# A change to a kernel

A Trainium2 kernel in raw Bass. Each change is traced through the code before it is run; then its result is given, and at the end why.

## The inputs

From the reference program:

~~~python
kernel_name = 'mk_gnn_ffn_d2_gnn_r32_1cc710'
~~~

The reference program's inputs, by name, type and shape:

~~~text
x: float32 [3125, 256]
src: int32 [50000]
dst: int32 [50000]
edge_weight: float32 [50000]
L0_gnn_weight: float32 [256, 256]
L0_gnn_bias: float32 [256]
L0_ffn_W_gat: float32 [256, 16]
L0_ffn_att_src: float32 [4, 4]
L0_ffn_att_dst: float32 [4, 4]
L0_ffn_b_gat: float32 [16]
L0_ffn_ln_gamma: float32 [16]
L0_ffn_ln_beta: float32 [16]
L0_ffn_W1: float32 [4, 256, 512]
L0_ffn_b1: float32 [4, 512]
L0_ffn_W2: float32 [4, 512, 256]
L0_ffn_b2: float32 [4, 256]
L0_ffn_edge_index: int32 [2, 32768]
L1_gnn_W1: float32 [256, 256]
L1_gnn_as1: float32 [4, 64]
L1_gnn_ad1: float32 [4, 64]
L1_gnn_b1: float32 [256]
L1_gnn_W2: float32 [256, 256]
L1_gnn_as2: float32 [4, 64]
L1_gnn_ad2: float32 [4, 64]
L1_gnn_b2: float32 [256]
L1_gnn_WN: float32 [256, 256]
L1_gnn_asN: float32 [4, 64]
L1_gnn_adN: float32 [4, 64]
L1_gnn_bN: float32 [256]
L1_ffn_Wr: float32 [256, 8]
L1_ffn_br: float32 [8]
L1_ffn_W1: float32 [8, 256, 512]
L1_ffn_b1: float32 [8, 512]
L1_ffn_W2: float32 [8, 512, 256]
L1_ffn_b2: float32 [8, 256]
L1_ffn_gamma: float32 [256]
L1_ffn_beta: float32 [256]
~~~

## The kernel

This version passes the check below. Parts that the changes do not touch are left out, as marked.

~~~python
from contextlib import ExitStack
import concourse.bass as bass
from concourse import mybir
P = 128
N = 3125
D = 256
E = 50000
EG = 32768
NT = (N + P - 1) // P
LAST = N - (NT - 1) * P
F = 512
WORK = 17476
PERM = 5
ALONE = 5
COPIES = 4
GN = 5
HEADS = 4
QD = 4
GROUP = 32
DB = 32
STEP = 2.0 ** 50
NS = 4 * NT
# ... lines 23 to 30 left out
AX = mybir.AxisListType
# ... lines 32 to 34 left out
I32 = mybir.dt.int32
# ... lines 36 to 41 left out
class Chain:
    def __init__(self, eng, sem):
        self.eng, self.sem, self.n, self.base, self.i, self.per = eng, sem, 0, 0, None, 0
    def enter(self, i, per):
        self.i, self.per, self.base, self.n = i, per, self.base + self.n, 0
    def leave(self, trips):
        assert self.n == self.per, (self.n, self.per)
        self.i, self.base, self.n = None, self.base + self.per * trips, 0
    def next(self, ins):
        ins.then_inc(self.sem, 1)
        self.n += 1
        at = self.base + self.n
        self.eng.wait_ge(self.sem, at if self.i is None else self.i * self.per + at)
def setup(nc, block, m, x_in):
    made, zeroed, iotas = m.sem("const_made"), m.sem("x_zeroed"), m.sem("iota_made")
    steps, prefixed = m.sem("setup_steps"), m.sem("setup_prefixed")
# ... lines 58 to 102 left out
    for k, at, n in blocks:
        ins = nc.tensor.transpose(m.psum[1][0:n, k * P:(k + 1) * P], hi[:, at:at + n], m.ident[:, :])
    ins.then_inc(turned, 1)
    for g in range(groups):
        hots = m.rank_hot[g % 2]
# ... lines 108 to 126 left out
    width = len(blocks) * P
    keys = m.rank_keys[:, 0:width]
    ps_before, ps_total, ps_own = m.psum[0][:, 0:NT], m.psum[0][:, 64:64 + NT], m.psum[0][:, 128:128 + NT]
    total, add, total_i = small
    def mark(g, b):
        ins = nc.vector.tensor_scalar(m.rank_hot[g % 2][:, b, 0:width], keys, float(g * NT + b), None, ALU.is_equal)
# ... lines 133 to 136 left out
    for k, at, n in blocks:
        ins = nc.vector.tensor_copy(keys[0:n, k * P:(k + 1) * P], m.psum[1][0:n, k * P:(k + 1) * P])
    chain.next(ins)
    for slot in slots:
        ins = nc.vector.memset(slot, 0.0)
# ... lines 142 to 144 left out
        at = slice(g * NT, (g + 1) * NT)
# ... lines 146 to 174 left out
    loaded, cleared, rec_filled = (m.sem(f"{name}_{s}") for s in ("loaded", "cleared", "recfilled"))
    steps, spans, spanned, passed, brought = (m.sem(f"{name}_{s}") for s in ("steps", "spans", "spanned", "passed", "brought"))
    keyed, turned, hot, owned, ends, sums, counted, taken = (
        m.sem(f"{name}_{s}") for s in ("keyed", "turned", "hot", "owned", "ends", "sums", "counted", "taken"))
    key, hi, val = m.sort_key[:, 0:fc], m.sort_hi[:, 0:fc], m.sort_val[:, 0:fc]
    w, lo_i, place = m.sort_w[:, 0:fc], m.sort_lo[:, 0:fc], m.sort_place[:, 0:fc]
    small = m.sort_small
    own, total, nchunk, cend, add = (small[:, k, 0:NT] for k in range(5))
    total_i = m.sort_small_i[:, :]
    slots = m.sort_hi2[:, 0:fc], m.sort_row_f[:, 0:fc]
    span, ps_span = m.fine_span, m.psum[1][:, 0:P]
    past, ps_bucket = m.work[0:NT, 0:ncol], m.psum[2][:, 0:ncol]
# ... lines 187 to 217 left out
        chain = Chain(dve, steps)
# ... lines 219 to 247 left out
    def __init__(self, m, name, key, val, key_in, val_in):
        self.loaded, self.cleared = m.sem(f"{name}_loaded"), m.sem(f"{name}_cleared")
        self.edges = key_in.shape[0]
        self.fc = columns_for(self.edges)
        self.key, self.val = key[:, 0:self.fc], val[:, 0:self.fc]
        self.parts = (self.key, key_in), (self.val, val_in)
# ... lines 254 to 267 left out
    steps, spans, spanned, hots, summed = (m.sem(f"{name}_{s}") for s in ("steps", "spans", "spanned", "hots", "summed"))
    keyed, turned_in, hot, owned, ends, sums, counted, taken = (
        m.sem(f"{name}_{s}") for s in ("keyed", "turnedin", "hot", "owned", "ends", "sums", "counted", "taken"))
    key, hi, val = keys.key, m.sort_hi[:, 0:fc], keys.val
    lo_i, place, slot = m.sort_lo[:, 0:fc], m.sort_place[:, 0:fc], m.sort_w[:, 0:fc]
    row, valid = m.sort_row[:, 0:fc], m.sort_hi2[:, 0:fc]
    small = m.fine_small
    own, nchunk, cend = small[:, 0, :], small[:, 1, :], small[:, 2, :]
    total, add = (small[:, 3 + k, 0:NT] for k in range(2))
    total_i = m.fine_small_i[:, 0:NT]
    slots = slot, m.sort_row_f[:, 0:fc]
# ... lines 279 to 293 left out
        chain = Chain(dve, steps)
# ... lines 295 to 304 left out
        to_row, to_col, high, low = (record[:, k, :] for k in range(4))
# ... lines 306 to 323 left out
        last = cend[:, NS - 1:NS]
# ... lines 325 to 333 left out
    return sum(1 for g in range(f + 1) if scaled_by_act(g))
def turn_edges(nc, block, m, name, record, rec):
    built, scaled, moved, steps = (m.sem(f"{name}_{s}") for s in ("built", "scaled", "moved", "steps"))
    ps = [m.psum[k][:, 0:NCS] for k in range(3)]
    ring = m.turned_ring
    RS = len(ring)
# ... lines 340 to 365 left out
        chain = Chain(dve, steps)
# ... lines 367 to 379 left out
    to_row, to_col, high, low = (record[:, k, :] for k in range(4))
    ps = [m.psum[6][:, 0:ncol], m.psum[7][:, 0:ncol]]
    col_hot = [m.perm_col[s][:, 0:ncol] for s in range(PERM)]
    row_hot = m.perm_row
# ... lines 384 to 430 left out
def merge_edges(nc, block, m, name, edges, rec_dram, rec, index, ranked, unpack):
    ncol = NCS
    steps, back = m.sem(f"{name}_steps"), m.sem(f"{name}_back")
    parts = m.work[:, 0:COPIES * 3 * ncol].rearrange("p (k c) -> p k c", k=COPIES)
    @block.sync
    def _(sp):
        sp.wait_ge(ranked, 1)
        for k in range(COPIES):
            sp.wait_ge(m.scatter_sent[k], 16 * ((columns_for(edges) - TURNED) // COPIES))
            sp.dma_start(parts[:, k, :], rec_dram[k][0:P * ncol, :].rearrange("(p c) k -> p (c k)", p=P)).then_inc(back, 16)
    @block.vector
    def _(dve):
        chain = Chain(dve, steps)
        unpack(dve)
        dve.wait_ge(back, 16 * COPIES)
        nc.vector.tensor_tensor(parts[:, 0, :], parts[:, 0, :], parts[:, 1, :], ALU.add)
        chain.next(nc.vector.tensor_tensor(parts[:, 2, :], parts[:, 2, :], parts[:, 3, :], ALU.add))
        chain.next(nc.vector.tensor_tensor(rec, rec, parts[:, 0, :], ALU.add))
        chain.next(nc.vector.tensor_tensor(rec, rec, parts[:, 2, :], ALU.add))
        low = rec.rearrange("p (c k) -> p c k", k=3)[:, :, 0]
# ... lines 451 to 457 stand in the diff
        self.m, self.src, self.dst = m, src, dst
    def sums(self, nc, chain, g):
        at = slice(g * GN, (g + 1) * GN)
        chain.next(nc.vector.tensor_reduce(self.mean[:, at], self.src[:, at, :], AX.X, ALU.add))
        nc.vector.tensor_scalar(self.mean[:, at], self.mean[:, at], -1.0 / D, None, ALU.mult).then_inc(self.summed, 1)
    def squares(self, nc, act, g):
# ... lines 464 to 470 stand in the diff
        nc.scalar.activation(self.std[:, at], self.var[:, at], ACT.Sqrt, scale=1.0 / D, bias=self.m.eps[:, 0:1]).then_inc(self.squared, 1)
    def scale(self, nc, dve, chain, g):
        at = slice(g * GN, (g + 1) * GN)
        dve.wait_ge(self.squared, g + 1)
        chain.next(nc.vector.reciprocal(self.std[:, at], self.std[:, at]))
        for t in range(g * GN, (g + 1) * GN):
            ins = nc.vector.tensor_scalar(self.dst[:, t, :], self.src[:, t, :], self.mean[:, t:t + 1], self.std[:, t:t + 1], ALU.add, ALU.mult)
        ins.then_inc(self.done, 1)
def norm_rows(nc, block, m, norm, loaded=None):
# ... lines 480 to 482 left out
        chain = Chain(dve, norm.steps)
# ... lines 484 to 495 left out
class Weights:
    def __init__(self, m, name, w_in, src_in, dst_in, bias_in):
        self.m, self.ins = m, (w_in, src_in, dst_in, bias_in)
        self.loaded, self.steps = m.sem(f"{name}_loaded"), m.sem(f"{name}_steps")
    def load(self, sp):
        m = self.m
        w_in, src_in, dst_in, bias_in = self.ins
        sp.dma_start(m.next_w[:, :, 0:D], w_in.rearrange("(k p) n -> p k n", p=P)).then_inc(self.loaded, 16)
# ... lines 504 to 506 left out
    def fold(self, nc, dve):
        m = self.m
        chain = Chain(dve, self.steps)
        dve.wait_ge(self.loaded, 64)
        for k in range(2):
# ... lines 512 to 518 stand in the diff
    w1 = dh + 1 if att else dh
    hw = HEADS * w1
    rw = hw + HEADS if att else width
    loaded, turned, copied, made, taken, stored, steps = (
        m.sem(f"{name}_{s}") for s in ("loaded", "turned", "copied", "made", "taken", "stored", "steps"))
    if att:
        folded, atted, at_taken = (m.sem(f"{name}_{s}") for s in ("folded", "atted", "attaken"))
    POOLED, COPIED = 7, 6
    if prior is not None:
        scaled, moved, placed, kept, after = (m.sem(f"{name}_{s}") for s in ("scaled", "moved", "placed", "kept", "settled"))
    if norm is not None:
        after = norm.done
    sums = m.acc[:, :, :].rearrange("p t d -> p (t d)")[:, 0:NS * (dh + 1)].rearrange("p (s w) -> p s w", s=NS)
    def places(g):
# ... lines 533 to 542 left out
    rows = m.acc
    xt = m.slot_xt
# ... lines 545 to 569 left out
    def _(act):
        def keep_ends(g):
            last = min(4 * g + 4, NT)
            act.wait_ge(atted, last)
            n = (last - 4 * g) * P
            nc.scalar.copy(m.at_rows[0:2 * HEADS, g * 4 * P:g * 4 * P + n], ps_a[g % 2][:, 0:n]).then_inc(at_taken, 1)
        def copies(g, half):
            act.wait_ge(scaled, g + 1)
            at = POOLED + half * (COPIED // 2)
            for out, part in places(g)[at:at + COPIED // 2]:
                ins = nc.scalar.copy(out, part)
# ... lines 581 to 592 stand in the diff
                act.wait_ge(made, t - XS + 1)
            if prior == 1:
                nc.scalar.activation(turned_tile(t), ps_t[t % TB], ACT.Relu).then_inc(copied, 1)
            else:
# ... lines 597 to 602 stand in the diff
            for g in range(NT // 4 - 1, (NT + 3) // 4):
                keep_ends(g)
    @block.tensor
    def _(pe):
        def turn(t):
            if t >= TB:
                pe.wait_ge(copied, t - TB + 1)
            if after is not None:
                pe.wait_ge(after, t // GN + 1)
# ... lines 612 to 649 left out
    def _(dve):
        chain = Chain(dve, steps)
        def divide(g):
            of = slice(4 * GN * g, 4 * GN * (g + 1))
# ... lines 654 to 662 left out
        def join(g):
            tiles = slice(GN * g, GN * (g + 1))
# ... lines 665 to 678 left out
        def take(t):
# ... lines 680 to 689 left out
            nc.vector.tensor_copy(rows[:, t, rows_ends], ps_h[t % TB][:, width:n_w]).then_inc(taken, 1)
        def ones_for(tiles):
            nc.vector.memset(rows[:, tiles, 0:hw].rearrange("p t (h w) -> p t h w", h=HEADS)[:, :, :, dh], 1.0)
        if prior is None:
            if att:
                ones_for(slice(0, NT))
                if not early:
# ... lines 697 to 707 stand in the diff
            divide(0)
            keep(0)
            divide(1)
# ... lines 711 to 722 left out
def sum_edges(nc, block, m, name, table, rec, index, bucket, bias_in, graphs):
    hot, summed, taken, biased, built, scaled, moved, steps, loaded, unpacked = (
        m.sem(f"{name}_{s}") for s in ("hot", "summed", "taken", "biased", "built", "scaled", "moved", "steps", "loaded", "unpacked"))
    own = columns_for(EG)
    fc = LATER + own
    row_hot = m.perm_row
    def of(g):
# ... lines 730 to 733 left out
    def due(c):
        n, per = fc, ready - behind - 1 - between
        return max(0, min(n, max(min(c * n // per, LATER), (c - between) * n // per)))
    f = m.sums
    RS, PS = len(f.rows), len(f.hot)
    landed = [m.dma_sem(f"{name}_landed{s}") for s in range(RS)]
# ... lines 740 to 762 left out
        chain = Chain(dve, steps)
# ... lines 764 to 828 left out
def attend_edges(nc, block, m, name, width, table, at_dram, nch, lows, rows_in, bucket, own_hot, starts, trip_count, weights=None, expert=None):
    dh = width // HEADS
    w1 = dh + 1
    hw = HEADS * w1
    rw = hw + HEADS
    U = GROUP // (2 * QD)
    PD = 2 * QD
    s_ = lambda n: m.sem(f"{name}_{n}")
    passed, staged, fenced, masked, turned, reduced, lifted, leaked, top, exped, shrunk, turned2, evacd, summed, taken, steps, acc_in, at_in, tabled, ready = (
        s_(n) for n in ("passed", "staged", "fenced", "masked", "turned", "reduced", "lifted", "leaked", "top", "exped", "shrunk", "turned2", "evacd", "summed", "taken", "steps",
                        "accin", "atin", "tabled", "ready"))
    landed = [m.dma_sem(f"{name}_landed{s}") for s in range(U)]
    f = m.flash
    rows = f.narrow_rows if width < D else [f.rows[s][:, :, 0:rw] for s in range(U)]
    acc = m.acc[:, :, :].rearrange("p t d -> p (t d)")[:, 0:NS * w1].rearrange("p (s w) -> p s w", s=NS)
    flat = m.psum_all[:, :, :].rearrange("p b n -> p (b n)")
# ... lines 845 to 850 left out
    reset = f.reset[:, 0:2 * nch]
    running = f.running
    dst, fifth_dst = f.dst[:, 0:nch], f.fifth_dst[:, 0:nch]
# ... lines 854 to 867 left out
        def gather(w, k, first=False):
# ... lines 869 to 911 left out
        def body(w, k, turn, last=None):
# ... lines 913 to 999 left out
        def body(w, k, last=None):
# ... lines 1001 to 1045 left out
        def body(w, k, last=None):
# ... lines 1047 to 1052 left out
        at = f.at[0:NS, :, :].rearrange("p q d -> p (q d)")
# ... lines 1054 to 1067 left out
    acc = m.acc[:, :, :].rearrange("p t d -> p (t d)")[:, 0:NS * (dh + 1)].rearrange("p (s w) -> p s w", s=NS)
# ... lines 1069 to 1072 left out
    pairs = [(acc[DB * h:DB * (h + 1), :, :].rearrange("p (t j) w -> p t j w", j=4)[:, :, j, 0:dh], h, j) for h in range(HEADS) for j in range(4)]
# ... lines 1074 to 1077 left out
    steps, scaled, moved, copied, placed, joined, based, turned, out, summed = (
        m.sem(f"{name}_{s}") for s in ("steps", "scaled", "moved", "copied", "placed", "joined", "based", "turned", "out", "summed"))
# ... lines 1080 to 1084 left out
    sums = m.acc[:, :, :].rearrange("p t d -> p (t d)")[:, 0:NS * (dh + 1)].rearrange("p (s w) -> p s w", s=NS)
# ... lines 1086 to 1356 left out
def experts(nc, block, m, name, ne, out, turned, norm, end):
# ... lines 1358 to 1402 left out
    def _(act):
        def gelu(e, i, s):
            for f in range(KF):
                act.wait_ge(hidden, i * KF + (e * trips * KF + f + 1))
                act.wait_ge(made, i * GN + (e * NT + 1))
                nc.scalar.activation(ht[s][:, f, :].rearrange("p (a n) -> p a n", a=2), ps_h[f % 2], ACT.Gelu,
                                     bias=m.b1[e % 2][:, f:f + 1]).then_inc(gelud, 1)
# ... lines 1410 to 1425 left out
    def _(dve):
        def add(e, i):
            for j in range(GN):
                t = i * GN + j
                gate = m.gates[:, e, bass.ds(t, 1)]
# ... lines 1431 to 1438 left out
        for e in range(ne):
            dve.wait_ge(m.expert_got[e], 32)
            if e == ne - 1:
                chain = Chain(dve, norm.steps)
                for i in range(trips):
# ... lines 1444 to 1446 left out
                    if i:
                        norm.scale(nc, dve, chain, i - 1)
                        end.group(nc, dve, i - 1)
                norm.scale(nc, dve, chain, trips - 1)
                end.group(nc, dve, trips - 1)
# ... lines 1452 to 1480 stand in the diff
    @block.vector
    def _(dve):
# ... lines 1483 to 1491 stand in the diff
        for e in range(1, NE):
            to = slots[:, NE - 1 - e, :]
            sp.dma_start(to[:, 0:2 * F].rearrange("p (k f) -> p k f", k=2), w1_in[e].rearrange("(k p) f -> p k f", p=P)).then_inc(loaded, 16)
            with nc.allow_non_contiguous_dma(reason="512 biases to the partitions of their features"):
                sp.dma_start(to[:, 2 * F + KF * D:2 * F + KF * D + KF], b1_in[e].rearrange("(k p) -> p k", p=P)).then_inc(loaded, 16)
            sp.dma_start(to[:, 2 * F:2 * F + KF * D].rearrange("p (k d) -> p k d", k=KF), w2_in[e].rearrange("(k p) d -> p k d", p=P)).then_inc(loaded, 16)
            sp.dma_start(to[:, 2 * F + KF * D + KF:], b2_in[e].partition_broadcast(P)).then_inc(loaded, 16)
# ... lines 1499 to 1529 stand in the diff
    def _(pe):
        def turn(c):
            pe.wait_ge(landed[c % RS], 16 * (c // RS + 1))
            if c >= 2:
# ... lines 1534 to 1537 left out
        def hide(c):
# ... lines 1539 to 1546 left out
            ins.then_inc(hidden, 1)
        def show(c, e):
            if c >= 2:
                pe.wait_ge(evacd, c - 1)
            for k in range(KF):
                pe.wait_ge(gelud, KF * c + k + 1)
                ins = nc.tensor.matmul(ps_y[c % 2], f.ht[c % 2][:, k, :], slots[:, e, 2 * F + k * D:2 * F + (k + 1) * D], start=k == 0, stop=k == KF - 1)
            ins.then_inc(made, 1)
# ... lines 1555 to 1566 stand in the diff
        pe.wait_ge(numbered, 1)
        pe.wait_ge(m.expert_early, 64)
        pe.wait_ge(loaded, 64 * (NE - 1))
# ... lines 1570 to 1579 left out
    def _(act):
# ... lines 1581 to 1587 left out
        act.wait_ge(numbered, 1)
        act.wait_ge(m.expert_early, 64)
        act.wait_ge(loaded, 64 * (NE - 1))
        for c in range(TILES):
# ... lines 1592 to 1595 left out
            if c >= 2:
                act.wait_ge(made, c - 1)
            act.wait_ge(hidden, c + 1)
# ... lines 1599 to 1606 stand in the diff
        by = lambda a: a.rearrange("p (k e t) -> p k e t", k=K, e=NE)
        sel, flat = by(f.sel), [P, K * NE, NT]
        lists = [sel[:, k, :, :].rearrange("p e t -> p t e") for k in range(K)]
        pairs = f.pairs.rearrange("p (t i j) -> p t i j", t=NT, i=NE)
        earlier = f.earlier.rearrange("p (t e) -> p t e", t=NT)
# ... lines 1612 to 1614 left out
        chain.next(nc.vector.scalar_tensor_tensor(lists[0], earlier, 1.0, mask, ALU.is_lt, ALU.mult))
        nc.vector.tensor_tensor(lists[1], mask, lists[0], ALU.subtract).then_inc(chosen, 1)
        dve.wait_ge(counted, 1)
        chain.next(nc.vector.tensor_copy(f.total, ps_total))
# ... lines 1619 to 1633 stand in the diff
        nc.vector.tensor_scalar(f.row_i, f.place_i, P - 1, None, ALU.bitwise_and)
# ... lines 1635 to 1681 stand in the diff
                e.update(zip(range(c, c + BATCH), numbers(mybir.EngineType.DVE, c)))
# ... lines 1683 to 1690 stand in the diff
            evacuate(c, e.pop(c))
# ... lines 1692 to 1707 stand in the diff
        self.m, self.norm = m, norm
    def begin(self, nc, dve):
        m = self.m
        dve.wait_ge(self.loaded, 32)
        nc.vector.tensor_tensor(m.x[:, :, :], m.x[:, :, :], m.prod[:, 0, :].unsqueeze(1).to_broadcast([P, NT, D]), ALU.add).then_inc(self.based, 1)
        dve.wait_ge(self.based, 1)
    def group(self, nc, dve, g):
# ... lines 1715 to 1717 left out
        nc.vector.tensor_tensor(m.xn[:, at, :], m.xn[:, at, :], m.bias[:, :].unsqueeze(1).to_broadcast([P, GN, D]), ALU.mult).then_inc(self.scaled, 1)
# ... lines 1719 to 1726 left out
    def store(self, block, y_out):
        m = self.m
        @block.sync
        def _(sp):
            n_stored = 0
            for g in range(NT // GN):
                sp.wait_ge(self.made, g + 1)
                first, last = g * GN, min((g + 1) * GN, NT - 1)
# ... lines 1735 to 1741 left out
def memory(nc, ctx):
    m = Memory()
    def sb(name, shape, dt=F32):
        return ctx.enter_context(nc.sbuf_tensor(name, shape, dt))
# ... lines 1746 to 1760 left out
    flat = m.xt[:, :, :].rearrange("p k n -> p (k n)")
# ... lines 1762 to 1814 left out
    m.small, m.idle = sb("small", [P, 16]), sb("idle", [P, 3])
    m.gates = sb("gates", [P, 4, NT])
    m.expert_rows = sb("expert_rows", [P, 14], I32)
# ... lines 1818 to 1824 stand in the diff
        for d in shape:
            n *= d
        v = m.work[:, at[0]:at[0] + n]
        at[0] += n
        if len(shape) == 2:
            v = v.rearrange("p (a b) -> p a b", a=shape[0])
        if len(shape) == 3:
            v = v.rearrange("p (a b c) -> p a b c", a=shape[0], b=shape[1])
        return v
# ... lines 1834 to 1840 left out
    slots = GROUP // (2 * QD)
# ... lines 1842 to 1859 left out
    m.w1, m.w2, m.b1, m.b2 = zip((view(2, F), view(4, D), view(4), view(D)), other)
    assert at[0] <= WORK
# ... lines 1862 to 1869 stand in the diff
    def small(n, dt=F32):
        v = flat[:, at_flat[0]:at_flat[0] + n]
# ... lines 1872 to 1894 stand in the diff
        if m.semaphores is None:
            m.semaphores = max(nc.free_semaphores) + 1 - 2 * SEMAPHORES
    def __enter__(self):
        nc, m = self.nc, self.m
        self.ctx = ExitStack()
        mine, other = m.semaphores + m.turn * SEMAPHORES, m.semaphores + (1 - m.turn) * SEMAPHORES
        numbers = iter(range(mine, mine + SEMAPHORES))
        m.sem = lambda name: self.ctx.enter_context(nc.semaphore(name, num=next(numbers)))
        self.block = nc.Block()
        block = self.block.__enter__()
        @block.sync
        def _(sp):
            sp.sem_clear(range(other, other + SEMAPHORES))
        m.turn = 1 - m.turn
        return block
    def __exit__(self, *error):
        self.block.__exit__(*error)
        return self.ctx.__exit__(*error)
def program(nc, a, y_out):
# ... lines 1914 to 1920 stand in the diff
        ends_gate = nc.dram_tensor("ends_gate", [2 * HEADS, NT * P], F32).ap()
        ends_att = nc.dram_tensor("ends_att", [2 * HEADS, NT * P], F32).ap()
        sorted_dram = [nc.dram_tensor(f"sorted{c}", [P * NCS + P, 3], F32).ap() for c in range(COPIES)]
        xn, hidden = m.xn[:, :, :], m.hidden
        m.scatter_sent = [m.dma_sem(f"scatter_sent{k}") for k in range(COPIES)]
        m.expert_early = m.dma_sem("expert_early")
# ... lines 1927 to 1931 left out
        def place(block, k):
# ... lines 1933 to 1959 left out
        with Stage(nc, m) as block:
            norm = Norm(m, "norm1", m.x[:, :, :], xn)
            project(nc, block, m, "gate", a["L0_ffn_W_gat"], 16, m.xn, table_gate, a["L0_ffn_att_src"], a["L0_ffn_att_dst"], ends_gate, norm=norm,
                    keep_rows=table_rows)
        layers = (("W1", "as1", "ad1", "b1"), ("W2", "as2", "ad2", "b2"), ("WN", "asN", "adN", "bN"))
        first_experts = a["L0_ffn_W1"], a["L0_ffn_b1"], a["L0_ffn_W2"], a["L0_ffn_b2"]
        def weights(k):
            return Weights(m, f"l{k}w", *(a["L1_gnn_" + s] for s in layers[k]))
        with Stage(nc, m) as block:
# ... lines 1969 to 1979 stand in the diff
        with Stage(nc, m) as block:
            norm = Norm(m, "norm4", xn, xn)
# ... lines 1982 to 2007 left out
~~~

## The check

Each version is built for the chip and then run in the instruction-level simulator with its race detector on. The run must end, and the outputs must be finite and agree with the reference within bounds. A version can fail by a data race, a semaphore race, a deadlock, NaN or inf, wrong values, a read of memory that it has not written, or a refusal by the build. The simulator fills memory that was never written with NaN and refuses most reads of bytes that still belong to an earlier tile.

## Change 1, to the kernel above

~~~diff
--- before.py
+++ after.py
@@ -451,7 +451,8 @@
         nc.vector.tensor_copy(index, rec.rearrange("p (c k) -> p c k", k=3)[:, :, 1])
         chain.next(nc.vector.tensor_scalar(low, low, -1.0, None, ALU.add))
 class Norm:
-    def __init__(self, m, name, src, dst):
+    def __init__(self, m, name, src, dst, scratch=None):
+        self.scratch = m.squares if scratch is None else scratch
         self.summed, self.squared, self.filled, self.steps, self.done = (
             m.sem(f"{name}_{s}") for s in ("summed", "squared", "filled", "steps", "done"))
         self.mean, self.var, self.std = (m.stats[:, k, 0:NT] for k in range(3))
@@ -464,7 +465,7 @@
         at = slice(g * GN, (g + 1) * GN)
         act.wait_ge(self.summed, g + 1)
         for t in range(g * GN, (g + 1) * GN):
-            ins = nc.scalar.activation(self.m.squares[:, t % GN, :], self.src[:, t, :], ACT.Square, bias=self.mean[:, t:t + 1],
+            ins = nc.scalar.activation(self.scratch[:, t % GN, :], self.src[:, t, :], ACT.Square, bias=self.mean[:, t:t + 1],
                                        accum_out=self.var[:, t:t + 1])
         ins.then_inc(self.filled, 1)
         act.wait_ge(self.filled, g + 1)
@@ -512,7 +513,7 @@
             chain.next(nc.vector.tensor_tensor(m.prod[:, :, :], m.next_w[:, :, 0:D], m.att[:, k, :].unsqueeze(1).to_broadcast([P, 2, D]), ALU.mult))
             chain.next(nc.vector.tensor_reduce(m.next_w[:, :, D + k * HEADS:D + (k + 1) * HEADS], m.prod[:, :, :].rearrange("p k (h c) -> p k h c", h=HEADS),
                                                AX.X, ALU.add))
-def project(nc, block, m, name, w_in, width, src, table, att_src=None, att_dst=None, at_dram=None, keep_t=None, after=None, prior=None, norm=None, others=(), keep_rows=None):
+def project(nc, block, m, name, w_in, width, src, table, att_src=None, att_dst=None, at_dram=None, keep_t=None, after=None, prior=None, norm=None, others=(), keep_rows=None, arrive=None):
     early = w_in is None
     att = early or att_src is not None
     dh = width // HEADS
@@ -581,12 +582,13 @@
             ins.then_inc(placed, 1)
         if norm is not None:
             norm.squares(nc, act, 0)
-            norm.squares(nc, act, 1)
+            if arrive is None:
+                norm.squares(nc, act, 1)
         if prior is not None:
             for half in range(4):
                 copies(half // 2, half % 2)
         for t in range(NT):
-            if norm is not None and t % GN == 0 and 0 < t // GN < NT // GN - 1:
+            if arrive is None and norm is not None and t % GN == 0 and 0 < t // GN < NT // GN - 1:
                 norm.squares(nc, act, t // GN + 1)
             act.wait_ge(turned, t + 1)
             if t >= XS and keep_t is None:
@@ -597,6 +599,8 @@
                 nc.scalar.copy(turned_tile(t), ps_t[t % TB]).then_inc(copied, 1)
             if prior is not None and t % GN in (2, 3) and t // GN + 2 < NT // GN:
                 copies(t // GN + 2, t % GN - 2)
+            if arrive is not None and t % GN == 1 and t // GN + 1 < NT // GN:
+                norm.squares(nc, act, t // GN + 1)
             if att and t % 4 == 3 and t >= 7:
                 keep_ends(t // 4 - 1)
         if att:
@@ -697,11 +701,19 @@
                     fold()
             if norm is not None:
                 norm_chain = Chain(dve, norm.steps)
-                for g in range(NT // GN):
+                for g in range(NT // GN if arrive is None else 1):
+                    if arrive is not None:
+                        arrive(dve, g)
                     norm.sums(nc, norm_chain, g)
                 norm.scale(nc, dve, norm_chain, 0)
             for t in range(NT):
-                if norm is not None and t % GN == 0 and t // GN + 1 < NT // GN:
+                more = norm is not None and t // GN + 1 < NT // GN
+                if more and arrive is None and t % GN == 0:
+                    norm.scale(nc, dve, norm_chain, t // GN + 1)
+                if more and arrive is not None and t % GN == 0:
+                    arrive(dve, t // GN + 1)
+                    norm.sums(nc, norm_chain, t // GN + 1)
+                if more and arrive is not None and t % GN == 3:
                     norm.scale(nc, dve, norm_chain, t // GN + 1)
                 take(t)
         else:
@@ -1452,29 +1464,43 @@
                 continue
             with dve.Fori(0, trips) as i:
                 add(e, i)
-def chosen_experts(nc, block, m, name, out, params, rows_dram, y_dram, gate_params, norm, weights):
+def chosen_experts(nc, block, m, name, out, params, rows_dram, y_dram, gate_params, weights):
     NE, K, SIDE = 4, 2, NT + 2
-    TILES, KF, BATCH = K * SIDE, F // P, 6
+    PARTS = ((0, 0, NT), (1, 0, CUT), (1, CUT, NT))
+    sizes = [last - first + 2 for _, first, last in PARTS]
+    starts = [sum(sizes[:p]) for p in range(len(PARTS))]
+    TILES, KF, BATCH = sum(sizes), F // P, 7
+    assert TILES % BATCH == 0
+    def part_of(c):
+        return max(p for p in range(len(PARTS)) if c >= starts[p])
+    def part_of_entry(n):
+        return 0 if n < NT else 1 if n < NT + CUT else 2
     loaded, chosen, counted, steps, hotted, matched, listed, numbered = (
         m.sem(f"{name}_{s}") for s in ("loaded", "chosen", "counted", "steps", "hotted", "matched", "listed", "numbered"))
     equal, turned, copied, staged, hidden, gelud, made, evacd, combined = (
         m.sem(f"{name}_{s}") for s in ("equal", "turned", "copied", "staged", "hidden", "gelud", "made", "evacd", "combined"))
     f = m.chosen
     RS, YS, BS = len(f.rows), len(f.y), len(f.back)
-    landed = [m.sem(f"{name}_landed{s}") for s in range(RS)]
-    stored = [m.sem(f"{name}_stored{s}") for s in range(YS)]
-    fetched = [m.sem(f"{name}_fetched{s}") for s in range(BS)]
+    landed = [m.dma_sem(f"{name}_landed{s}") for s in range(RS)]
+    stored = [m.dma_sem(f"{name}_stored{s}") for s in range(YS)]
+    fetched = [m.dma_sem(f"{name}_fetched{s}") for s in range(BS)]
     w1_in, b1_in, w2_in, b2_in = params
     slots = f.weights
     ps_before, ps_total = m.psum[1][:, 0:K * NE * NT], m.psum[2][:, 0:K * NE * NT]
-    ps_list = m.psum[1][:, 256:256 + TILES]
+    ps_list = m.psum[1][:, 256:256 + 2 * SIDE * len(PARTS)].rearrange("p (k c) -> p k c", k=len(PARTS))
     ps_t = [m.psum[b][:, 0:2 * P].rearrange("p (k n) -> p k n", k=2) for b in (0, 7)]
     ps_h = [m.psum[3 + b] for b in range(2)]
     ps_y = [m.psum[5 + b][:, 0:D] for b in range(2)]
-    FROM = SIDE + 7
+    FROM = starts[1] + 7
+    until = starts[2] + 5
     def returns(c):
-        n, per = NT, TILES - FROM
-        return range((c - FROM) * n // per, (c + 1 - FROM) * n // per) if c >= FROM else range(0)
+        if c < FROM:
+            return range(0)
+        if c <= until:
+            per = until - FROM
+            return range((c - FROM) * NT // per, (c + 1 - FROM) * NT // per) if c < until else range(0)
+        per = TILES - until - 1
+        return range(NT + (c - until - 1) * CUT // per, NT + (c - until) * CUT // per)
     def numbers(engine, c):
         return nc.values_load_multi_w_load_instructions(f.number_i[0:1, c:c + BATCH], [engine], min_val=0, max_val=NE - 1,
                                                         skip_runtime_bounds_check_because="3 minus a count of at most three true comparisons")[1]
@@ -1483,9 +1509,9 @@
         chain = Chain(dve, steps)
         chain.next(nc.vector.memset(f.reset, 1.0))
         chain.next(nc.vector.memset(f.reset.rearrange("p (e t) -> p e t", t=NT)[:, :, 0], 0.0))
+        chain.next(nc.vector.memset(f.reset.rearrange("p (k e t) -> p k e t", k=K, e=NE)[:, 1, :, CUT], 0.0))
         chain.next(nc.vector.memset(f.reset8, 1.0))
-        chain.next(nc.vector.memset(f.reset8.rearrange("p (k e) -> p k e", k=K)[:, :, 0], 0.0))
-        chain.next(nc.vector.tensor_scalar(f.token, m.iota[:, 0:NT], float(P), m.pid[:, 0:1], ALU.mult, ALU.add))
+        chain.next(nc.vector.memset(f.reset8.rearrange("p (k e) -> p k e", e=NE)[:, :, 0], 0.0))
     on_scalar, mask = gate_nodes(nc, block, m, "gates", *gate_params)
     @block.sync
     def _(sp):
@@ -1499,31 +1525,34 @@
         weights.load(sp)
         for c in range(TILES):
             sp.wait_ge(evacd, c + 1)
-            sp.dma_start(y_dram[c // SIDE][c % SIDE * P:(c % SIDE + 1) * P, :], f.y[c % YS]).then_inc(stored[c % YS], 16)
+            p = part_of(c)
+            sp.dma_start(y_dram[p][(c - starts[p]) * P:(c - starts[p] + 1) * P, :], f.y[c % YS]).then_inc(stored[c % YS], 16)
     @block.gpsimd
     def _(pool):
         def fetch(c):
-            if c % SIDE == 0:
-                pool.wait_ge(listed, c // SIDE + 1)
+            if c in starts:
+                pool.wait_ge(listed, starts.index(c) + 1)
             if c >= RS:
                 pool.wait_ge(turned, c - RS + 1)
             nc.gpsimd.indirect_dma_start(
                 out=f.rows[c % RS], out_offset=None, in_=rows_dram,
                 in_offset=bass.IndirectOffsetOnAxis(ap=f.list_i[:, c:c + 1], axis=0)).then_inc(landed[c % RS], 16)
         def bring_back(n):
-            if n % NT == 0:
+            p = part_of_entry(n)
+            if n in (0, NT, NT + CUT):
                 for s in range(YS):
-                    pool.wait_ge(stored[s], 16 * len(range(s, SIDE * (n // NT + 1), YS)))
+                    pool.wait_ge(stored[s], 16 * len(range(s, starts[p] + sizes[p], YS)))
             if n >= BS:
                 pool.wait_ge(combined, n - BS + 1)
             nc.gpsimd.indirect_dma_start(
-                out=f.back[n % BS], out_offset=None, in_=y_dram[n // NT],
+                out=f.back[n % BS], out_offset=None, in_=y_dram[p],
                 in_offset=bass.IndirectOffsetOnAxis(ap=f.place_i[:, n:n + 1], axis=0)).then_inc(fetched[n % BS], 16)
         pool.wait_ge(m.rows_kept, 16 * (NT // GN))
         for c in range(TILES):
             fetch(c)
-            for n in returns(c):
-                bring_back(n)
+            if c < until:
+                for n in returns(c):
+                    bring_back(n)
         for n in range(NT, K * NT):
             bring_back(n)
     @block.tensor
@@ -1555,12 +1584,14 @@
         pe.wait_ge(chosen, 1)
         nc.tensor.matmul(ps_before, m.before[:, :], f.sel, start=True, stop=True)
         nc.tensor.matmul(ps_total, m.ones[:, :], f.sel, start=True, stop=True).then_inc(counted, 1)
-        for k in range(K):
-            for t in range(NT):
-                if t % GN == 0:
-                    pe.wait_ge(hotted, (k * NT + t) // GN + 1)
-                ins = nc.tensor.matmul(ps_list[:, k * SIDE:(k + 1) * SIDE], f.row_hot[:, k * NT + t, :], f.col_hot[:, k * NT + t, :],
-                                       start=t == 0, stop=t == NT - 1)
+        n_hot = 0
+        for p, (k, first, last) in enumerate(PARTS):
+            for t in range(first, last):
+                if (t - first) % GN == 0:
+                    n_hot += 1
+                    pe.wait_ge(hotted, n_hot)
+                ins = nc.tensor.matmul(ps_list[:, p, :], f.row_hot[:, k * NT + t, :], f.col_hot[:, k * NT + t, :],
+                                       start=t == first, stop=t == last - 1)
             ins.then_inc(matched, 1)
         turn(0)
         turn(1)
@@ -1599,8 +1630,12 @@
             for j in range(KF):
                 nc.scalar.activation(f.ht[c % 2][:, j, :], ps_h[c % 2][:, j * P:(j + 1) * P], ACT.Gelu,
                                      bias=slots[:, e[c % BATCH], 2 * F + KF * D + j:2 * F + KF * D + j + 1]).then_inc(gelud, 1)
-        for g in range(NT // GN):
-            norm.squares(nc, act, g)
+    def combine(dve, n):
+        t = n % NT
+        dve.wait_ge(fetched[n % BS], 16 * (n // BS + 1))
+        if n >= NT:
+            dve.wait_ge(combined, n - NT + 1)
+        nc.vector.scalar_tensor_tensor(out[:, t, :], f.back[n % BS], f.gate[:, n:n + 1], out[:, t, :], ALU.mult, ALU.add).then_inc(combined, 1)
     @block.vector
     def _(dve):
         chain = Chain(dve, m.sem(f"{name}_more"))
@@ -1619,15 +1654,19 @@
         nc.vector.tensor_tensor(f.place, ps_before, f.total, ALU.subtract)
         chain.next(nc.vector.tensor_tensor_scan(f.upto, f.reset, f.total, 0.0, ALU.mult, ALU.add))
         nc.vector.tensor_tensor(f.place, f.place, f.upto, ALU.add)
-        chain.next(nc.vector.tensor_scalar(f.count, f.upto.rearrange("p (e t) -> p e t", t=NT)[:, :, NT - 1], float(P - 1), None, ALU.add))
+        for p, (k, first, last) in enumerate(PARTS):
+            ins = nc.vector.tensor_scalar(f.count[:, p * NE:(p + 1) * NE], by(f.upto)[:, k, :, last - 1], float(P - 1), None, ALU.add)
+        chain.next(ins)
         chain.next(nc.vector.tensor_copy(f.count_i, f.count))
         chain.next(nc.vector.tensor_scalar(f.count_i, f.count_i, 7, None, ALU.logical_shift_right))
         chain.next(nc.vector.tensor_copy(f.tiles, f.count_i))
         chain.next(nc.vector.tensor_tensor_scan(f.ends, f.reset8, f.tiles, 0.0, ALU.mult, ALU.add))
         chain.next(nc.vector.tensor_tensor(f.base, f.ends, f.tiles, ALU.subtract))
         chain.next(nc.vector.tensor_scalar(f.base, f.base, float(P), None, ALU.mult))
-        by_expert = f.place.rearrange("p (e t) -> p e t", t=NT)
-        chain.next(nc.vector.tensor_tensor(by_expert, by_expert, f.base.unsqueeze(2).to_broadcast(flat), ALU.add))
+        for p, (k, first, last) in enumerate(PARTS):
+            places = by(f.place)[:, k, :, first:last]
+            ins = nc.vector.tensor_tensor(places, places, f.base[:, p * NE:(p + 1) * NE].unsqueeze(2).to_broadcast([P, NE, last - first]), ALU.add)
+        chain.next(ins)
         chain.next(nc.vector.tensor_tensor(f.place, f.place, f.sel, ALU.mult))
         chain.next(nc.vector.tensor_reduce(f.pos.rearrange("p (k t) -> p k t", k=K), by(f.place).rearrange("p k e t -> p k t e"), AX.X, ALU.add))
         chain.next(nc.vector.tensor_copy(f.place_i, f.pos))
@@ -1635,47 +1674,37 @@
         chain.next(nc.vector.tensor_scalar(f.col_i, f.place_i, 7, None, ALU.logical_shift_right))
         nc.vector.tensor_copy(f.row, f.row_i)
         chain.next(nc.vector.tensor_copy(f.col, f.col_i))
-        def hots(k):
-            for g in range(NT // GN):
-                at = slice(k * NT + g * GN, k * NT + (g + 1) * GN)
-                n = k * (NT // GN) + g + 1
-                nc.vector.tensor_tensor(f.col_hot[:, at, :], m.iota[:, 0:SIDE].unsqueeze(1).to_broadcast([P, GN, SIDE]),
-                                        f.col[:, at].unsqueeze(2).to_broadcast([P, GN, SIDE]), ALU.is_equal).then_inc(equal, 1)
-                nc.vector.tensor_tensor(f.row_hot[:, at, :], m.iota[:, :].unsqueeze(1).to_broadcast([P, GN, P]),
-                                        f.row[:, at].unsqueeze(2).to_broadcast([P, GN, P]), ALU.is_equal)
+        n_hot = [0]
+        def hots(p):
+            k, first, last = PARTS[p]
+            for t in range(first, last, GN):
+                many = min(GN, last - t)
+                at, tiles = slice(k * NT + t, k * NT + t + many), slice(t, t + many)
+                n_hot[0] += 1
+                n = n_hot[0]
+                nc.vector.tensor_tensor(f.col_raw[:, at, :], m.iota[:, 0:SIDE].unsqueeze(1).to_broadcast([P, many, SIDE]),
+                                        f.col[:, at].unsqueeze(2).to_broadcast([P, many, SIDE]), ALU.is_equal).then_inc(equal, 1)
+                nc.vector.tensor_tensor(f.row_hot[:, at, :], m.iota[:, :].unsqueeze(1).to_broadcast([P, many, P]),
+                                        f.row[:, at].unsqueeze(2).to_broadcast([P, many, P]), ALU.is_equal)
                 dve.wait_ge(equal, n)
-                nc.vector.tensor_tensor(f.col_hot[:, at, :], f.col_hot[:, at, :],
-                                        f.token[:, g * GN:(g + 1) * GN].unsqueeze(2).to_broadcast([P, GN, SIDE]), ALU.mult).then_inc(hotted, 1)
-        def take_list(k):
-            dve.wait_ge(matched, k + 1)
-            nc.vector.tensor_copy(f.list_i[:, k * SIDE:(k + 1) * SIDE], ps_list[:, k * SIDE:(k + 1) * SIDE]).then_inc(listed, 1)
+                nc.vector.tensor_tensor(f.col_hot[:, at, 0:SIDE], f.col_raw[:, at, :], m.iota[:, tiles].unsqueeze(2).to_broadcast([P, many, SIDE]), ALU.mult)
+                nc.vector.tensor_scalar(f.col_hot[:, at, SIDE:2 * SIDE], f.col_raw[:, at, :], m.pid[:, 0:1], None, ALU.mult).then_inc(hotted, 1)
+        def take_list(p):
+            n = sizes[p]
+            dve.wait_ge(matched, len(PARTS) if p else 1)
+            chain.next(nc.vector.tensor_copy(f.low[:, starts[p]:starts[p] + n], ps_list[:, p, SIDE:SIDE + n]))
+            nc.vector.scalar_tensor_tensor(f.list_i[:, starts[p]:starts[p] + n], ps_list[:, p, 0:n], float(P), f.low[:, starts[p]:starts[p] + n], ALU.mult, ALU.add).then_inc(listed, 1)
         hots(0)
-        past = f.past.rearrange("p (k c e) -> p k c e", k=K, c=SIDE)
-        bounds = f.ends.rearrange("p (k e) -> p k e", k=K)[:, :, 0:NE - 1]
-        chain.next(nc.vector.tensor_tensor(past, m.iota[:, 0:SIDE].unsqueeze(1).unsqueeze(3).to_broadcast([P, K, SIDE, NE - 1]),
-                                           bounds.unsqueeze(2).to_broadcast([P, K, SIDE, NE - 1]), ALU.is_ge))
-        chain.next(nc.vector.tensor_reduce(f.number.rearrange("p (k c) -> p k c", k=K), past, AX.X, ALU.add))
+        past = f.past.rearrange("p (c e) -> p c e", e=NE - 1)
+        for p in range(len(PARTS)):
+            of = [P, sizes[p], NE - 1]
+            ins = nc.vector.tensor_tensor(past[:, starts[p]:starts[p] + sizes[p], :], m.iota[:, 0:sizes[p]].unsqueeze(2).to_broadcast(of),
+                                          f.ends[:, p * NE:(p + 1) * NE - 1].unsqueeze(1).to_broadcast(of), ALU.is_ge)
+        chain.next(ins)
+        chain.next(nc.vector.tensor_reduce(f.number, past, AX.X, ALU.add))
         take_list(0)
         chain.next(nc.vector.tensor_scalar(f.number, f.number, -1.0, float(NE - 1), ALU.mult, ALU.add))
         nc.vector.tensor_copy(f.number_i, f.number).then_inc(numbered, 1)
-        hots(1)
-        chain.next(nc.vector.tensor_tensor(by(f.place), sel, m.gates[:, :, :].unsqueeze(1).to_broadcast([P, K, NE, NT]), ALU.mult))
-        chain.next(nc.vector.tensor_reduce(f.gate.rearrange("p (k t) -> p k t", k=K), by(f.place).rearrange("p k e t -> p k t e"), AX.X, ALU.add))
-        take_list(1)
-        def evacuate(c, e):
-            dve.wait_ge(made, c + 1)
-            if c >= YS:
-                dve.wait_ge(stored[c % YS], 16 * (c // YS))
-            nc.vector.tensor_tensor(f.y[c % YS], ps_y[c % 2], slots[:, e, 2 * F + KF * D + KF:], ALU.add).then_inc(evacd, 1)
-        def combine(n):
-            t = n % NT
-            dve.wait_ge(fetched[n % BS], 16 * (n // BS + 1))
-            if n >= NT:
-                dve.wait_ge(combined, n - NT + 1)
-            nc.vector.scalar_tensor_tensor(out[:, t, :], f.back[n % BS], f.gate[:, n:n + 1], out[:, t, :], ALU.mult, ALU.add).then_inc(combined, 1)
-        dve.wait_ge(numbered, 1)
-        dve.wait_ge(m.expert_early, 64)
-        dve.wait_ge(loaded, 64 * (NE - 1))
         e = {}
         def stage(c):
             if c % BATCH == 0:
@@ -1683,8 +1712,22 @@
             if c >= 2:
                 dve.wait_ge(hidden, c - 1)
             nc.vector.tensor_copy(f.w1[c % 2].rearrange("p k f -> p (k f)"), slots[:, e[c], 0:2 * F]).then_inc(staged, 1)
+        dve.wait_ge(numbered, 1)
+        dve.wait_ge(m.expert_early, 64)
+        dve.wait_ge(loaded, 64 * (NE - 1))
         stage(0)
         stage(1)
+        hots(1)
+        hots(2)
+        chain.next(nc.vector.tensor_tensor(by(f.place), sel, m.gates[:, :, :].unsqueeze(1).to_broadcast([P, K, NE, NT]), ALU.mult))
+        chain.next(nc.vector.tensor_reduce(f.gate.rearrange("p (k t) -> p k t", k=K), by(f.place).rearrange("p k e t -> p k t e"), AX.X, ALU.add))
+        take_list(1)
+        take_list(2)
+        def evacuate(c, e):
+            dve.wait_ge(made, c + 1)
+            if c >= YS:
+                dve.wait_ge(stored[c % YS], 16 * (c // YS))
+            nc.vector.tensor_tensor(f.y[c % YS], ps_y[c % 2], slots[:, e, 2 * F + KF * D + KF:], ALU.add).then_inc(evacd, 1)
         for c in range(TILES):
             if c + 2 < TILES:
                 stage(c + 2)
@@ -1692,16 +1735,12 @@
             if c == FROM - 4:
                 weights.fold(nc, dve)
             for n in returns(c):
-                combine(n)
-        norm_chain = Chain(dve, norm.steps)
-        for g in range(NT // GN):
-            for n in range(NT + g * GN, NT + (g + 1) * GN):
-                combine(n)
-            dve.wait_ge(combined, NT + (g + 1) * GN)
-            norm.sums(nc, norm_chain, g)
-            if g:
-                norm.scale(nc, dve, norm_chain, g - 1)
-        norm.scale(nc, dve, norm_chain, NT // GN - 1)
+                combine(dve, n)
+    def arrive(dve, g):
+        for n in range(max(NT + CUT, NT + g * GN), NT + (g + 1) * GN):
+            combine(dve, n)
+        dve.wait_ge(combined, NT + (g + 1) * GN)
+    return arrive
 class Finish:
     def __init__(self, m, norm):
         self.loaded, self.based, self.scaled, self.made, self.stored = (m.sem(f"fin_{s}") for s in ("loaded", "based", "scaled", "made", "stored"))
@@ -1818,7 +1857,7 @@
     m.finish_rows = [m.work[:, b:b + GN * D].rearrange("p (t d) -> p t d", t=GN) for b in (0, GN * D, 2 * GN * D)]
     m.slot_xt = [m.work[:, 256 * j:256 * (j + 1)].rearrange("p (k n) -> p k n", k=2) for j in range(4)]
     m.w_mat = m.work[:, 1100:1100 + 2 * (D + 2 * HEADS)].rearrange("p (k n) -> p k n", k=2)
-    m.at_rows = m.work[:, 2000:2000 + NT * P]
+    m.at_rows = m.work[:, 2400:2400 + NT * P]
     at = [0]
     def view(*shape):
         n = 1
@@ -1862,8 +1901,9 @@
     f = m.chosen = Memory()
     at[0] = 15000 - 3 * 2308
     f.weights = view(4, 2308)
-    at[0] = 2000
-    f.rows, f.y, f.w1 = [view(D) for _ in range(4)], [view(D) for _ in range(4)], [view(2, F) for _ in range(2)]
+    f.squares = m.work[:, 1100:1100 + GN * D].rearrange("p (k d) -> p k d", k=GN)
+    at[0] = 2400
+    f.rows, f.y, f.w1 = [view(D) for _ in range(4)], [view(D) for _ in range(3)], [view(2, F) for _ in range(2)]
     f.xt, f.ht = [view(2, P) for _ in range(3)], [view(4, P) for _ in range(2)]
     assert at[0] <= 15000 - 3 * 2308
     at_flat = [0]
@@ -1872,23 +1912,26 @@
         at_flat[0] += n
         return v if dt == F32 else v.bitcast(dt)
     f.sel, f.place, f.upto, f.total, f.reset = (small(8 * NT) for _ in range(5))
-    f.pairs, f.earlier, f.token = small(16 * NT), small(4 * NT), small(NT)
-    f.count, f.tiles, f.ends, f.base, f.reset8 = (small(8) for _ in range(5))
-    f.count_i = small(8, I32)
+    f.pairs, f.earlier = small(16 * NT), small(4 * NT)
+    f.count, f.tiles, f.ends, f.base, f.reset8 = (small(12) for _ in range(5))
+    f.count_i = small(12, I32)
     f.pos, f.row, f.col, f.gate = (small(2 * NT) for _ in range(4))
     f.place_i, f.row_i, f.col_i = (small(2 * NT, I32) for _ in range(3))
-    f.past, f.number = small(6 * (NT + 2)), small(2 * (NT + 2))
-    f.number_i, f.list_i = (small(2 * (NT + 2), I32) for _ in range(2))
+    f.past, f.number = small(3 * (2 * NT + 6)), small(2 * NT + 6)
+    f.number_i, f.list_i = (small(2 * NT + 6, I32) for _ in range(2))
     f.back = [small(D) for _ in range(8)]
-    f.col_hot = small(2 * NT * (NT + 2)).rearrange("p (c n) -> p c n", c=2 * NT)
+    f.low = small(2 * NT + 6)
+    f.col_raw = small(NT * (NT + 2)).bitcast(BF16).rearrange("p (c n) -> p c n", c=2 * NT)
     assert at_flat[0] <= 2 * NT * P
-    f.row_hot = m.acc[:, :, :].rearrange("p t d -> p (t d)")[:, 0:2 * NT * P].rearrange("p (c n) -> p c n", c=2 * NT)
+    f.row_hot = m.acc[:, :, :].rearrange("p t d -> p (t d)")[:, 0:NT * P].bitcast(BF16).rearrange("p (c n) -> p c n", c=2 * NT)
+    f.col_hot = m.acc[:, :, :].rearrange("p t d -> p (t d)")[:, NT * P:NT * P + 2 * NT * (NT + 2)].bitcast(BF16).rearrange("p (c n) -> p c n", c=2 * NT)
     m.next_w = m.rec[:, 0:2 * (D + 2 * HEADS)].rearrange("p (k n) -> p k n", k=2)
     m.next_bias = m.rec[:, 600:600 + D]
     m.psum_all = ctx.enter_context(nc.psum_tensor("psum", [P, 8, 512], F32))
     m.psum = [m.psum_all[:, k, :] for k in range(8)]
     return m
 SEMAPHORES = 52
+CUT = 18
 class Stage:
     def __init__(self, nc, m):
         self.nc, self.m = nc, m
@@ -1914,7 +1957,7 @@
     with ExitStack() as ctx:
         m = memory(nc, ctx)
         table_rows = nc.dram_tensor("table_rows", [NT * P, D], F32).ap()
-        table_y = [nc.dram_tensor(f"table_y{k}", [(NT + 2) * P, D], F32).ap() for k in range(2)]
+        table_y = [nc.dram_tensor(f"table_y{k}", [(n + 2) * P, D], F32).ap() for k, n in enumerate((NT, CUT, NT - CUT))]
         table_sum = nc.dram_tensor("table_sum", [NT * P, D], F32).ap()
         table_gate = nc.dram_tensor("table_gate", [NT * P, 24], F32).ap()
         table_att = nc.dram_tensor("table_att", [NT * P, D + 2 * HEADS], F32).ap()
@@ -1969,11 +2012,14 @@
             attend_edges(nc, block, m, "gatt", 16, table_gate, ends_gate, NCFG, m.lows[0], m.sources[0], m.bucket[1], m.own_hot[0][0:NS, :],
                          m.starts[0][:, :], m.trips[0:1, 1:2], expert=first_experts)
         with Stage(nc, m) as block:
-            chosen_experts(nc, block, m, "ffn0", m.x, first_experts, table_rows, table_y,
-                           (a["L0_ffn_b_gat"], a["L0_ffn_ln_gamma"], a["L0_ffn_ln_beta"]), Norm(m, "norm2", m.x[:, :, :], xn), weights(0))
+            arrive = chosen_experts(nc, block, m, "ffn0", m.x, first_experts, table_rows, table_y,
+                                    (a["L0_ffn_b_gat"], a["L0_ffn_ln_gamma"], a["L0_ffn_ln_beta"]), weights(0))
+            project(nc, block, m, "l0p", None, D, m.xn, table_att, at_dram=ends_att,
+                    norm=Norm(m, "norm2", m.x[:, :, :], xn, m.chosen.squares), arrive=arrive)
         for k in range(len(layers)):
-            with Stage(nc, m) as block:
-                project(nc, block, m, f"l{k}p", None, D, m.xn if k == 0 else hidden, table_att, at_dram=ends_att, prior=k - 1 if k else None)
+            if k:
+                with Stage(nc, m) as block:
+                    project(nc, block, m, f"l{k}p", None, D, hidden, table_att, at_dram=ends_att, prior=k - 1)
             with Stage(nc, m) as block:
                 attend_edges(nc, block, m, f"l{k}e", D, table_att, ends_att, NCF, m.lows[1], m.sources[1], m.bucket[2], m.own_hot[1][0:NS, :],
                              m.starts[1][:, :], m.trips[0:1, 2:3], weights=weights(k + 1) if k + 1 < len(layers) else None)
~~~

### Trace

1. Hunks in order.
 - `Norm`: optional `scratch`, replacing `m.squares` in `squares`.
 - `project`: `arrive`; `squares(g+1)` moves to `t % GN == 1`, `sums(g+1)` to `t % GN == 0`, `scale(g+1)` to `t % GN == 3`.
 - `chosen_experts`: three `PARTS`, BATCH 7, `dma_sem` for landed/stored/fetched, `ps_list` as 3 x 54 columns of bank 1, new `returns`, resets, fetch and bring_back.
 - PE list matmuls per part; ACT loses the norm squares; `combine` moves out.
 - DVE: count, base, hots, lists and past per part; stages before `hots(1)`; the tail becomes `arrive`.
 - Memory: `at_rows` 2000 to 2400, YS 3, `f.squares`, bf16 hots in `m.acc`, sizes 12 and 56, `CUT = 18`, three `table_y`.
 - Program: the expert stage and `l0p` share one Stage.

2. Constants. NT = 25 and SIDE = 27. `sizes` = 27, 20, 9; `starts` = 0, 27, 47; TILES = 56 = 8*7, so the assert holds. FROM = 34 and until = 52. `returns(34..51)` covers n = 0..24, `returns(52)` is empty, and 53, 54, 55 give 25..30, 31..36, 37..42. The final 43..49 fall to `arrive`: g = 3 takes 43 and 44, g = 4 takes 45..49, and g = 0..2 take none. All 50 entries appear once, in order.

3. Can a part overflow its tiles? List 0 holds the lower chosen expert, so three experts at most; list 1 likewise. Three pads give at most 381 rows. Part 1 has 2304 tokens, so (2304+256)/128 = 20. Part 2 with all 896 rows gives 9. Part 0 with 3200 gives 27. All equal their sizes, and `table_y` has the same number of rows.

4. Numbering. `f.reset` is 0 at t = 0 of each (k,e) and at `[:, 1, :, CUT]`, so the scan restarts at tile 18 of list 1. Counts read `by(f.upto)[:, k, :, last - 1]`, t = 24, 17, 24, each being the running total of its own part. `reset8` restarts every four of twelve. Bases are added over `first:last` per part. `past` has 56*3 = 168 columns and `small(3 * 56)` supplies them. The three writes cover 0:27, 27:47 and 47:56, so nothing unwritten is reduced.

5. bf16 precision. `col_hot` holds tile number (at most 24) and `m.pid` (at most 127), both exact in bf16. The lists become `ps * 128 + low` with one PSUM operand and one SBUF operand, legal for VectorE, which the PSUM page limits to one PSUM tensor input. `f.low` is written under `chain.next` before the read. The matmul is [128,128] by [128,54], both bf16.

6. Bank 1 holds `ps_before` 0:200 and `ps_list` 256:418. Does PE write it while DVE reads it? Part 0 is gated by hotted 1..5, after DVE has read `ps_before` under the chain. After matched 1, part 1 needs hotted 6. `hots(1)` is issued after `take_list(0)`, whose PSUM reads precede it on the FIFO DVE, and the following number steps are waited by chain. So the part 0 read is over. Part 2 writes follow part 1 without a DVE read, because `take_list(1)` waits `len(PARTS)` = 3. Hots per part are 5, 4, 2, and PE counts the same groups. The Trainium skill's PSUM page says `first_mm` clears bits, not data; the groups run one after another, so part 0 and part 1 sums survive.

7. hots: `col_raw` is written with `equal`, waited at n, then read. The last write carries `hotted`; the earlier `row_hot` and `col_hot` writes are ahead of it on the same strict FIFO.

8. Stored semaphores. Pool waits for part 0: 16*9 on each of three. Could tile 27's store fill that count early? `evacuate(27)` waits `stored[0] >= 144` before writing y, and SP stores tile 27 only after evacd 28. So one store per semaphore is in flight. For part 1 the counts are 16, 16, 15; for part 2, 19, 19, 18. The same wait protects them. `landed` is guarded by turned, `fetched` by combined.

9. Pool against DVE. At c = 34 Pool needs tile 26 stored, which DVE finished well before. `bring_back(24)` at c = 51 waits combined 17, that is combine(16), done at DVE c = 45 (returns(45) is 15, 16 by 11*25//18 = 15 and 12*25//18 = 16: only 15). Corrected: combine(16) falls at c = 46. PE needs tiles only slightly beyond 46 for that, all fetched. Then Pool fetches 52..55, the last needing turned 52, before DVE's blocking combine(25) at c = 53; that turn runs ahead of tile 53. `bring_back(42)` waits combined 35, given at c = 54. `bring_back(43)` needs evacd 56, given at c = 55 before its combines. No cycle.

10. Merged stage, PSUM. Project's PE `turn(0)` waits `norm.done` 1. DVE gives it after every evacuate and after `squared` 1, which ACT gives after its last gelu. All readers of banks 0 and 3..7 are finished.

11. Merged stage, SBUF. `ones_for` writes `m.acc`, where row_hot (0:3200) and col_hot (3200:4550) lie; PE's reads ended at matched 3, waited in `take_list`. `at_rows` is 2400:5600 over rows, y and w1 (2400:6240). ACT writes it at t = 7 at the earliest. By then the gathers were transposed, and w1 was read before the last gelu. Are the y stores complete? For tiles 18 and 19, yes: stored all is waited before n = 43. But t = 7 is earlier than arrive(3) on DVE at t = 10. `keep_ends(0)` writes columns 2400:2912, inside rows 2400:3424, not y. `keep_ends(1)` at t = 11 writes 2912:3424, still rows; `keep_ends(2)` at t = 15 reaches y at 3424. ACT passed `squares(3)` at t = 11, which waits summed 4, after arrive(3) and the fetch behind all stores. That closes it.
 `f.squares` is 1100:2380, between `slot_xt` (ends 1024) and 2400. `next_w` is folded at c = 30 under chain, before `norm.done`.

12. Does the norm schedule deadlock? squares(1) on ACT at t = 1 waits summed 2, issued by DVE at t = 0 before take(0). scale(1) on DVE at t = 3 waits squared 2, needing only turned 2. PE's turn(5) waits done 2, given before take(3), with made 3 needed for take(2). A turn lookahead of at most 2 is safe; a lookahead of 3 would lock. At t = 15, 16 and 18 the same holds for g = 4. The PE loop lines are left out, and so is TB.

13. `arrive(g)` waits combined 30, 35, 40, 45, 50, so sums read finished tiles of `m.x`.

14. Space. `at_flat`: 1000+500+72+200+150+224+112+2048+56+675 = 5037 of 6400. Work: 2400+1024+768+2048+768+1024 = 8032, limit 8076. Stage semaphores printed: 17+1+2 for experts, 10 for project, 5 for norm = 35; before, 17+16+1+2+5 = 41, and both add gate_nodes, so fewer than the passing 52. The body of `dma_sem` and the place of `m.squares` against the moved `at_rows` are left out.

15. Weighing. Every printed suspicion closes. The riskiest new access is `at_rows` over `f.y` while stores may be live, closed by `act.wait_ge(self.summed, g + 1)` at t = 11. What remains is the unseen PE lookahead and `dma_sem`. The forecast is a pass, with a hang as the main alternative.

Verdict before the run: it passes the check (chance of passing: 77 in 100).

### Result

The version passed the check. It also gave the right result on a Trainium2 chip.

## Why change 1 passed

A near version failed with a data race:

~~~text
RaceCondition: Single-core race (core 0)
WRITE(xt) without proper synchronization with prior op READ(xt) which is DVE instruction #4065, but this WRITE is only synchronized with DVE instructions through #4064.
Prior Instruction I-31314 : DVE TensorScalarPtr wait:S[ffn0_more]>=25 out=[dt.int32@xt_set+2229:[[6400, 128], [1, 20]]] in=[dt.float32@psum_set+822:[[4096, 128], [1, 20]], 128, dt.float32@xt_set+4306:[[6400, 128], [1, 20]]] op0=AluOpType.mult reverse0=False op1=AluOpType.add reverse1=False apply_transpose=False is_tensor_scalar_addr=False is_scalar_tensor_tensor=True is_tensor_tensor_scan=False negate_second_output=False  update:S[ffn0_listed]++1
[cut]
~~~

From that version to this one:

~~~diff
--- before.py
+++ after.py
@@ -1551,7 +1551,8 @@
         for c in range(TILES):
             fetch(c)
-            for n in returns(c):
-                bring_back(n)
-        for n in range(NT + CUT, K * NT):
+            if c < until:
+                for n in returns(c):
+                    bring_back(n)
+        for n in range(NT, K * NT):
             bring_back(n)
     @block.tensor
@@ -1692,6 +1693,6 @@
             n = sizes[p]
             dve.wait_ge(matched, len(PARTS) if p else 1)
-            chain.next(nc.vector.tensor_copy(f.low[:, 0:n], ps_list[:, p, SIDE:SIDE + n]))
-            nc.vector.scalar_tensor_tensor(f.list_i[:, starts[p]:starts[p] + n], ps_list[:, p, 0:n], float(P), f.low[:, 0:n], ALU.mult, ALU.add).then_inc(listed, 1)
+            chain.next(nc.vector.tensor_copy(f.low[:, starts[p]:starts[p] + n], ps_list[:, p, SIDE:SIDE + n]))
+            nc.vector.scalar_tensor_tensor(f.list_i[:, starts[p]:starts[p] + n], ps_list[:, p, 0:n], float(P), f.low[:, starts[p]:starts[p] + n], ALU.mult, ALU.add).then_inc(listed, 1)
         hots(0)
         past = f.past.rearrange("p (c e) -> p c e", e=NE - 1)
@@ -1920,5 +1921,5 @@
     f.number_i, f.list_i = (small(2 * NT + 6, I32) for _ in range(2))
     f.back = [small(D) for _ in range(8)]
-    f.low = small(NT + 2)
+    f.low = small(2 * NT + 6)
     f.col_raw = small(NT * (NT + 2)).bitcast(BF16).rearrange("p (c n) -> p c n", c=2 * NT)
     assert at_flat[0] <= 2 * NT * P
~~~

The easiest break is the scratch `f.low`. `take_list(1)` and `take_list(2)` run back to back. Each ends in a `scalar_tensor_tensor` that increments only `listed`, which DVE does not wait on before the next copy into `f.low`; `matched` is already required at 3 for list 1.

The kept line is `f.low[:, starts[p]:starts[p] + n]` with `f.low = small(2 * NT + 6)`. The slices 0:27, 27:47 and 47:56 are disjoint, so no copy overwrites what an earlier list still reads.

The near version used `f.low[:, 0:n]` for every list. The message names the reader: 20 columns, `list_i` at 2229 (2202 + 27) and `f.low` at 4306, updating `ffn0_listed`. That is list 1. The writer's own line is cut, but the only write in this stage to those `f.low` columns that follows this read is the `tensor_copy` of `take_list(2)` into columns 0:9. The message says it is synchronised only through #4064, while the reader is #4065. List 0 was protected by the `chain.next` steps that follow it.

That this same-engine overwrite on DVE must be synchronised with the earlier reader comes from the message. The Trainium skill's VectorE page measures only stale read-after-write there, so harm from this write-after-read on a chip is not run. The bring_back loop also differs, but does not touch `f.low`.

The trace in hindsight. The outcome was forecast, but the place that broke the near version was not closed. Step 5 checks only that `f.low` is written before it is read; it never asks whether the next list's copy may overwrite it, and step 15's "Every printed suspicion closes" covers no such question. The recounts hold: `f.low` starts at 4306, the flat total is 5037, the work total 8032 against 8076, and `returns` covers 0 to 42. Steps 6, 8 and 11 carry other real risks: bank 1, the store counts and `at_rows` over `f.y`. Step 12 rested on the left-out PE lookahead and step 14 on the left-out `dma_sem` and `m.squares`; the passing runs settle these for this version.

To carry over. When a helper that fills and reads a scratch slice is called twice in a row on VectorE, check that the second call's write is either to other columns or behind a wait or an explicit drain that covers the first call's last reader, not only that each read follows its own write.
